# A change to a kernel

A Trainium2 kernel in raw Bass. Each change is traced through the code before it is run; then its result is given, and at the end why.

## The inputs

From the reference program:

~~~python
kernel_name = 'mk_gnn_resnorm_d4_gnn_r8_10e350'
~~~

The reference program's inputs, by name, type and shape:

~~~text
x: float32 [12500, 32]
src: int32 [200000]
dst: int32 [200000]
edge_attr_32: float32 [200000, 32]
edge_attr_4: float32 [200000, 4]
L0_gnn_beta1: float32 [1]
L0_gnn_beta2: float32 [1]
L0_gnn_beta3: float32 [1]
L1_gnn_W1: float32 [32, 64]
L1_gnn_b1: float32 [64]
L1_gnn_W2: float32 [64, 256]
L1_gnn_b2: float32 [256]
L1_gnn_si_w0: float32 [8, 8]
L1_gnn_si_w1: float32 [8, 8]
L2_gnn_lambda_max: float32 [1]
L2_gnn_cheb_W: float32 [96, 32]
L2_gnn_cheb_b: float32 [32]
L2_gnn_src_W: float32 [32, 32]
L2_gnn_src_b: float32 [32]
L2_gnn_dst_W: float32 [32, 32]
L2_gnn_dst_b: float32 [32]
L2_gnn_attn: float32 [1, 32]
L3_gnn_W_l_in: float32 [64, 32]
L3_gnn_b_l_in: float32 [64]
L3_gnn_W_r_in: float32 [64, 32]
L3_gnn_W_l_out: float32 [32, 64]
L3_gnn_b_l_out: float32 [32]
L3_gnn_W_r_out: float32 [32, 64]
~~~

## The kernel

This version passes the check below. Parts that the changes do not touch are left out, as marked.

~~~python
import concourse.bass as bass
from concourse import mybir
from contextlib import ExitStack, contextmanager
from itertools import count
F32 = mybir.dt.float32
BF16 = mybir.dt.bfloat16
I32 = mybir.dt.int32
ALU = mybir.AluOpType
ACT = mybir.ActivationFunctionType
AX = mybir.AxisListType
P = 128
N = 12500
E = 200000
D = 32
NT = (N + P - 1) // P
# ... lines 16 to 25 stand in the diff
G7, NG = 7, NT // 7
EPS_LN = 1e-5
EPS_NORM = 1e-12
MH = 64
def unique(nc, name):
    return f"{name}_{next(_names)}"
_names = count()
def sbuf(nc, name, shape, dt):
    return nc.sbuf_tensor(unique(nc, name), shape, dt)
def psum(nc, name, shape, dt):
    return nc.psum_tensor(unique(nc, name), shape, dt)
@contextmanager
def phase(nc, *names):
    with ExitStack() as stack:
        sems = [stack.enter_context(nc.semaphore(unique(nc, n))) for n in names]
        yield sems
        if sems:
            nums = sorted(s.num for s in sems)
            while nums:
                run = 1
                while run < len(nums) and nums[run] == nums[0] + run:
                    run += 1
                nc.gpsimd.dma_reset(range(nums[0], nums[0] + run))
                nc.gpsimd.sem_clear(range(nums[0], nums[0] + run))
                nums = nums[run:]
            nc.all_engine_barrier()
def over(ap, n, shape):
    return ap.unsqueeze(n).broadcast_to(shape)
def build(nc, A, out):
    ctx = ExitStack()
    with ctx:
        def sb(name, shape, dt=F32):
            return ctx.enter_context(sbuf(nc, name, shape, dt))
# ... lines 59 to 62 left out
        srcw = dram("srcw", (E + U, 1), I32)
        attw = dram("attw", (E + U, AW), F32)
        recs = dram("recs", (MAXU, P, RW), I32)
        ident = sb("ident", [P, P])
        tri = sb("tri", [P, P])
        onesq = sb("onesq", [P, P])
        iota16 = sb("iota16", [P, U])
        nid = sb("nid", [P, NT], I32)
        degf = sb("degf", [P, NT])
        startf = sb("startf", [P, NT])
# ... lines 73 to 87 stand in the diff
        s_attr = ctx.enter_context(nc.semaphore("attributes_copied"))
        def make_constants():
            with phase(nc, "iota_done", "const_loaded") as (iota_done, const_loaded), \
                    sbuf(nc, "io", [P, P], I32) as io, sbuf(nc, "pc", [P, 1], I32) as pc, \
                    sbuf(nc, "iof", [P, P], F32) as iof, sbuf(nc, "pcf", [P, 1], F32) as pcf, \
# ... lines 93 to 123 left out
        def count_and_order():
            CH = 16
            pe_ctx = ExitStack()
            with pe_ctx:
# ... lines 128 to 139 left out
                with phase(nc, "dst_loaded", "srcs_copied", "onehot", "used", "hist_zero", "iota_ready") as \
# ... lines 141 to 175 left out
                    def _(pe):
# ... lines 177 to 179 left out
                        with pe.Fori(0, EC // (2 * CH)) as it:
                            for h in range(2):
                                pe.wait_ge(onehot, 2 * it + h + 1)
                                pe.sem_inc(tally, 1)
                                for c in range(CH):
                                    last = nc.tensor.matmul(hist[:], ohh[:, h, c], ohl[:, h, c], start=False, stop=False)
# ... lines 186 to 290 left out
        def load_order():
            with ExitStack() as st:
# ... lines 293 to 296 left out
                ki = s2("ki", [P, NT], I32)
                nu = s2("nu", [P, NT])
                uf = s2("uf", [P, NT + 1])
# ... lines 300 to 302 left out
                with phase(nc, "order_loaded", "deg_ready", "transposed", "diag_ready", "spread") as \
# ... lines 304 to 308 left out
                    def _(dve):
# ... lines 310 to 318 left out
                        nc.vector.tensor_scalar(diag[:], ident[0:NT, 0:NT], kcol[:, 0:1], None, ALU.mult).then_inc(diag_ready, 1)
# ... lines 320 to 323 left out
                        dve.drain()
                        nc.vector.tensor_scalar(ki[:], ki[:], 4, None, ALU.logical_shift_right)
                        dve.drain()
                        nc.vector.tensor_scalar(nu[:], ki[:], 1.0, None, ALU.max)
                        nc.vector.memset(uf[:, 0:1], 0.0)
# ... lines 329 to 405 stand in the diff
                staged, free, got = sem[0:2], sem[2:4], sem[4:6]
                @block.vector
                def _(dve):
                    nc.vector.memset(xs[:], 0.0)
                    dve.drain()
                    with dve.Fori(0, NG // 2) as it:
# ... lines 412 to 414 left out
                        for h in range(2):
                            dve.wait_ge(got[h], 16 * G7 * (it + 1))
                            dve.sem_inc(tally, 1)
# ... lines 418 to 422 left out
                def _(pool):
                    with pool.Fori(0, NG // 2) as it:
                        for h in range(2):
                            pool.wait_ge(staged[h], it + 1)
                            pool.sem_inc(tally, 1)
                            for c in range(G7):
                                nc.gpsimd.indirect_dma_start(
                                    out=xs[:, h, c], out_offset=None, in_=A["x"],
                                    in_offset=bass.IndirectOffsetOnAxis(ap=ixs[:, h, c:c + 1], axis=0),
                                    bounds_check=N - 1, oob_is_err=False).then_inc(got[h], 16)
        def scatter_rows(dest, source, width, bound=None):
            with sbuf(nc, "ixs", [P, 2, G7], I32) as ixs, sbuf(nc, "rs", [P, 2, G7, width], F32) as rs, \
                    phase(nc, "staged0", "staged1", "free0", "free1", "stored0", "stored1") as sem, nc.Block() as block:
                staged, free, stored = sem[0:2], sem[2:4], sem[4:6]
                @block.scalar
                def _(act):
                    with act.Fori(0, NG // 2) as it:
                        for h in range(2):
                            act.wait_ge(free[h], it + 1)
                            act.sem_inc(tally, 1)
                            t0 = (2 * it + h) * G7
                            nc.scalar.copy(ixs[:, h], nid[:, bass.ds(t0, G7)]).then_inc(staged[h], 1)
                            nc.scalar.copy(rs[:, h], source[:, bass.ds(t0, G7), 0:width]).then_inc(staged[h], 1)
                @block.gpsimd
                def _(pool):
# ... lines 448 to 450 left out
                    with pool.Fori(0, NG // 2) as it:
                        for h in range(2):
                            pool.wait_ge(staged[h], 2 * it + 2)
                            pool.sem_inc(tally, 1)
                            for c in range(G7):
                                nc.gpsimd.indirect_dma_start(
                                    out=dest, out_offset=bass.IndirectOffsetOnAxis(ap=ixs[:, h, c:c + 1], axis=0),
                                    in_=rs[:, h, c], in_offset=None, **more).then_inc(stored[h], 16)
                        for h in range(2):
# ... lines 460 to 468 stand in the diff
            nk = pool.value_load(rec[0:1, h, R_NK:R_NK + 1], min_val=0, max_val=U)
            for c in range(U):
                with pool.If(nk > c):
                    nc.gpsimd.indirect_dma_start(out=g[:, h, c], out_offset=None, in_=table,
                                                 in_offset=bass.IndirectOffsetOnAxis(ap=rec[:, h, c:c + 1], axis=0)).then_inc(got, 16)
        def wait_rows(eng, h, it, full, got, total):
            eng.wait_ge(full, 16 * (it + 1))
            eng.sem_inc(tally, 1)
            t = eng.value_load(rec[0:1, h, R_TILE:R_TILE + 1], min_val=0, max_val=NT - 1)
            nk = eng.value_load(rec[0:1, h, R_NK:R_NK + 1], min_val=0, max_val=U)
            eng.reg_add(total[h], total[h], nk)
# ... lines 480 to 517 stand in the diff
                            sum_rows(dve, g[:, h], valid[:, h], t, h, valid, wp, red, D)
# ... lines 519 to 559 stand in the diff
                            logits(dve, h, over(mine, 1, [P, U, D]), wp[:, h], lg[:, h], valid[:, h])
                            dve.drain()
                            m_t = mx[:, bass.ds(t, 1)]
                            nc.vector.tensor_reduce(st[:, h, 3:4], lg[:, h], axis=AX.X, op=ALU.min)
                            nc.vector.tensor_copy(st[:, h, 0:1], m_t)
# ... lines 565 to 578 stand in the diff
            dve.drain()
            nc.vector.scalar_tensor_tensor(lg, lg, scale, valid, ALU.mult, ALU.add)
        def node_product(source, kin, weight, m, finish):
            with sbuf(nc, "stage", [P, G7, kin], F32) as stage, sbuf(nc, "xt", [kin, G7 * P], F32) as xt, \
                    psum(nc, "tp", [kin, 2, 4 * P], F32) as tp, psum(nc, "po", [P, 512], F32) as po, \
# ... lines 584 to 587 left out
                def _(act):
                    with act.Fori(0, NG) as i:
                        act.wait_ge(finished, i + 1)
                        act.sem_inc(tally, 1)
                        nc.scalar.copy(stage[:], source[:, bass.ds(i * G7, G7), :]).then_inc(staged, 1)
                        act.wait_ge(transposed, i + 1)
                        act.sem_inc(tally, 1)
# ... lines 595 to 598 left out
                def _(pe):
                    with pe.Fori(0, NG) as i:
                        pe.wait_ge(staged, i + 1)
                        pe.sem_inc(tally, 1)
                        for c in range(G7):
                            last = nc.tensor.transpose(tpf[:, c * P:(c + 1) * P], stage[:, c], ident[:])
                        last.then_inc(transposed, 1)
                        pe.wait_ge(copied, i + 1)
                        pe.sem_inc(tally, 1)
                        for c in range(G7):
                            last = nc.tensor.matmul(po[:, c * m:(c + 1) * m], xt[:, c * P:(c + 1) * P], weight, start=True, stop=True)
# ... lines 610 to 618 left out
        def with_sqrt(before, after, name="root"):
# ... lines 620 to 678 left out
        own = row[:, :, 0:D]
# ... lines 680 to 721 left out
        lin = big[:, 2 * NT * D:3 * NT * D].rearrange("p (t f) -> p t f", f=D)
        with ExitStack() as st:
            s2 = lambda n, sh, dt=F32: st.enter_context(sbuf(nc, n, sh, dt))
            selfw = s2("selfw", [D, D])
# ... lines 726 to 738 stand in the diff
                    sp.dma_start(selfw[0:8, 0:8], A["si_w0"]).then_inc(weights_loaded, 16)
                    for m in range(3):
                        for i in range(8):
                            sp.dma_start(selfw[8 + 3 * i + m:9 + 3 * i + m, 8 + 8 * m:16 + 8 * m], A["si_w1"][i:i + 1, :]).then_inc(weights_loaded, 16)
                    sp.dma_start(w1[:], A["W1"]).then_inc(weights_loaded, 16)
                    sp.dma_start(b1[:], A["b1"].rearrange("(a b) -> a b", b=1)).then_inc(weights_loaded, 16)
                    w2_in = A["W2"].rearrange("h (k c) -> h k c", k=4)
                    b2_in = A["b2"].rearrange("(z k c) -> z k c", z=1, k=4)
                    for k, of in enumerate((0, 3, 1, 2)):
                        sp.dma_start(w2[0:MH, k], w2_in[:, of]).then_inc(weights_loaded, 16)
                        sp.dma_start(w2[MH:MH + 1, k], b2_in[:, of]).then_inc(weights_loaded, 16)
                    sp.wait_ge(weights_loaded, 16 * (1 + 24 + 2 + 8))
# ... lines 751 to 859 left out
        with ExitStack() as st:
# ... lines 861 to 866 left out
            with phase(nc, "weights_loaded") as (weights_loaded,), nc.Block() as block:
                @block.sync
                def _(sp):
# ... lines 870 to 873 left out
                    sp.dma_start(wout[:, 0:D], A["W_l_out_T"]).then_inc(weights_loaded, 16)
                    sp.dma_start(wout[:, D:2 * D], A["W_r_out_T"]).then_inc(weights_loaded, 16)
                    sp.dma_start(bout[:], spread(A["b_l_out"], D)).then_inc(weights_loaded, 16)
                    sp.wait_ge(weights_loaded, 16 * 6)
# ... lines 878 to 896 left out
            def last_sum(dve):
                nc.vector.tensor_tensor(scratch, agg[:, :, 0:D], aux[:], ALU.add)
                dve.drain()
                nc.vector.tensor_tensor(scratch, scratch, x[:], ALU.add)
# ... lines 901 to 1041 stand in the diff
    "si_w0": "L1_gnn_si_w0", "si_w1": "L1_gnn_si_w1", "lambda_max": "L2_gnn_lambda_max", "cheb_W": "L2_gnn_cheb_W",
    "cheb_b": "L2_gnn_cheb_b", "src_W": "L2_gnn_src_W", "src_b": "L2_gnn_src_b", "dst_W": "L2_gnn_dst_W",
    "dst_b": "L2_gnn_dst_b", "attn": "L2_gnn_attn", "b_l_in": "L3_gnn_b_l_in", "b_l_out": "L3_gnn_b_l_out",
}
_TURNED = {"W_l_in_T": "L3_gnn_W_l_in", "W_r_in_T": "L3_gnn_W_r_in", "W_l_out_T": "L3_gnn_W_l_out", "W_r_out_T": "L3_gnn_W_r_out"}
# ... lines 1047 to 1060 left out
~~~

## The check

Each version is built for the chip and then run in the instruction-level simulator with its race detector on. The run must end, and the outputs must be finite and agree with the reference within bounds. A version can fail by a data race, a semaphore race, a deadlock, NaN or inf, wrong values, a read of memory that it has not written, or a refusal by the build. The simulator fills memory that was never written with NaN and refuses most reads of bytes that still belong to an earlier tile. The race detector takes semaphore waits and drains, with what follows from them, as order. Queue order serves between TensorE's matmuls and transposes, except in the row-tile case below; on another engine it does not order a compute instruction's write after an earlier compute instruction's read, whatever the distance. It also counts as data races, when nothing orders them, two engines on one PSUM bank and 32-partition quadrant, reads included; two matmuls from different row tiles of one tiling mode into one bank and quadrant; and two Pool instructions in which different Q7 cores both read or both write the same 16 partitions, the cores being counted from each operand's start partition. A wait on an engine's compute instruction covers its earlier compute instructions. Most reads of SBUF or PSUM bytes last written under another tensor's name are refused, padding included.

## Change 1, to the kernel above

~~~diff
--- before.py
+++ after.py
@@ -16,10 +16,11 @@
 NP = NT * P
 EP, EC = 125, E // 125
 U = 16
+B = 4
 W = D + 2
 ONE, RN = D, D + 1
 SPLIT = 64
-MAXU = NT + E // U + 2
+MAXU = NT + E // U + 6
 AW = 36
 R_BASE, R_NV, R_TILE, R_NK, RW = 16, 17, 18, 19, 20
 BIG = 1e30
@@ -73,15 +74,16 @@
         kmax = sb("kmax", [P, NT])
         tcol = sb("tcol", [P, NT], I32)
         ulim = sb("ulim", [P, NT + 1], I32)
-        ucnt = sb("ucnt", [P, 2], I32)
+        ulimf = sb("ulimf", [P, NT + 1])
+        ucnt = sb("ucnt", [P, 1], I32)
         x = sb("x", [P, NT, D])
         row = sb("row", [P, NT, W])
         agg = sb("agg", [P, NT, D + 1])
         aux = sb("aux", [P, NT, D])
         mx = sb("mx", [P, NT])
         small = sb("small", [P, 6, NT])
-        g = sb("g", [P, 2, U, W])
-        rec = sb("rec", [P, 2, RW], I32)
+        g = sb("g", [P, B, U, W])
+        rec = sb("rec", [P, B, RW], I32)
         big = sb("big", [P, NT * 96])
         negbeta = sb("negbeta", [P, 3])
         tally = ctx.enter_context(nc.semaphore("tally"))
@@ -329,77 +331,81 @@
                         dve.drain()
                         nc.vector.tensor_tensor_scan(uf[:, 1:NT + 1], nu[:], z1[:].broadcast_to([P, NT]), 0.0, ALU.add, ALU.add)
                         dve.drain()
+                        nc.vector.tensor_copy(ulimf[:], uf[:])
+                        nc.vector.tensor_scalar(ki[:, 0:1], uf[:, NT:NT + 1], float(B - 1), None, ALU.add)
+                        dve.drain()
+                        nc.vector.memset(uf[:, NT:NT + 1], float(1 << 20))
+                        nc.vector.tensor_scalar(ucnt[:], ki[:, 0:1], B.bit_length() - 1, None, ALU.logical_shift_right)
+                        dve.drain()
                         nc.vector.tensor_copy(ulim[:], uf[:])
-                        dve.drain()
-                        nc.vector.tensor_copy(ucnt[:, 0:1], ulim[:, NT:NT + 1])
-                        nc.vector.tensor_scalar(ki[:, 0:1], uf[:, NT:NT + 1], 1.0, None, ALU.add)
-                        dve.drain()
-                        nc.vector.tensor_scalar(ucnt[:, 1:2], ki[:, 0:1], 1, None, ALU.logical_shift_right)
                     @block.tensor
                     def _(pe):
                         pe.wait_ge(deg_ready, 1)
                         nc.tensor.transpose(tps[:], degf[:], ident[:]).then_inc(transposed, 1)
                         pe.wait_ge(diag_ready, 1)
                         nc.tensor.matmul(kps[:], onesq[0:NT, :], diag[:], start=True, stop=True).then_inc(spread, 1)
+        def groups(eng):
+            return eng.value_load(ucnt[0:1, 0:1], min_val=1, max_val=MAXU // B)
         def write_records():
-            with sbuf(nc, "k0", [P, 1], F32) as k0, sbuf(nc, "bi", [P, 1], I32) as bi, \
-                    sbuf(nc, "win", [P, U], I32) as win, sbuf(nc, "rb", [P, RW], I32) as rb, \
-                    sbuf(nc, "nv", [P, 1], F32) as nv, sbuf(nc, "vd", [P, U], F32) as vd, \
-                    phase(nc, "base_ready", "window", "rec_ready", "rec_stored") as (base_ready, window, rec_ready, rec_stored), \
+            with sbuf(nc, "k0", [P, B], F32) as k0, sbuf(nc, "bi", [P, B], I32) as bi, \
+                    sbuf(nc, "win", [P, B, U], I32) as win, sbuf(nc, "rb", [P, B, RW], I32) as rb, \
+                    sbuf(nc, "nv", [P, B], F32) as nv, sbuf(nc, "nk", [P, B], F32) as nk, \
+                    sbuf(nc, "vd", [P, B, U], F32) as vd, sbuf(nc, "uu", [P, B], F32) as uu, \
+                    phase(nc, "base_ready", "rec_ready", "rec_left", "rec_stored", "win0", "win1", "win2", "win3") as sem, \
                     nc.Block() as block:
+                base_ready, rec_ready, rec_left, rec_stored, window = sem[0], sem[1], sem[2], sem[3], sem[4:]
                 @block.vector
                 def _(dve):
-                    with dve.Fori(0, NT) as t:
-                        u0 = dve.value_load(ulim[0:1, bass.ds(t, 1)], min_val=0, max_val=MAXU)
-                        u1 = dve.value_load(ulim[0:1, bass.ds(t + 1, 1)], min_val=0, max_val=MAXU)
-                        nc.vector.memset(k0[:], 0.0)
-                        dve.drain()
-                        with dve.Fori(u0, u1) as u:
-                            nc.vector.tensor_scalar(bi[:], startf[:, bass.ds(t, 1)], k0[:, 0:1], float(E), ALU.add, ALU.min).then_inc(base_ready, 1)
-                            nc.vector.tensor_tensor(nv[:], degf[:, bass.ds(t, 1)], k0[:], ALU.subtract)
-                            dve.drain()
-                            nc.vector.tensor_scalar(vd[:], iota16[:], nv[:, 0:1], None, ALU.is_lt)
-                            dve.drain()
-                            dve.wait_ge(window, 16 * (u + 1))
-                            dve.wait_ge(rec_stored, u + 1)
-                            nc.vector.tensor_tensor(rb[:, 0:U], win[:], vd[:], ALU.mult)
-                            nc.vector.tensor_copy(rb[:, R_BASE:R_BASE + 1], bi[:])
-                            nc.vector.tensor_copy(rb[:, R_NV:R_NV + 1].bitcast(F32), nv[:])
-                            dve.drain()
-                            nc.vector.tensor_copy(rb[:, R_TILE:R_TILE + 1], tcol[:, bass.ds(t, 1)])
-                            nc.vector.tensor_scalar(nv[:], kmax[:, bass.ds(t, 1)], k0[:, 0:1], float(U), ALU.subtract, ALU.min)
-                            dve.drain()
-                            nc.vector.tensor_copy(rb[:, R_NK:R_NK + 1], nv[:])
-                            nc.vector.tensor_scalar(k0[:], k0[:], float(U), None, ALU.add)
-                            dve.drain().then_inc(rec_ready, 1)
-                    n = dve.value_load(ucnt[0:1, 0:1], min_val=1, max_val=MAXU - 1)
-                    dve.wait_ge(rec_stored, n + 1)
-                    dve.sem_inc(tally, 1)
-                    nc.vector.memset(rb[:], 0)
-                    dve.drain().then_inc(rec_ready, 1)
+                    nc.vector.tensor_copy(uu[:], iota16[:, 0:B])
+                    tile = dve.alloc_register(unique(nc, "tile"))
+                    dve.reg_mov(tile, 0)
+                    dve.drain()
+                    with dve.Fori(0, groups(dve)) as it:
+                        ts = []
+                        for b in range(B):
+                            last = dve.value_load(ulim[0:1, bass.ds(dve.snap(tile, min_val=0, max_val=NT - 1) + 1, 1)], min_val=0, max_val=1 << 20)
+                            with dve.If(last == it * B + b):
+                                dve.reg_add(tile, tile, 1)
+                            t = dve.snap(tile, min_val=0, max_val=NT - 1)
+                            ts.append(t)
+                            nc.vector.tensor_scalar(k0[:, b:b + 1], ulimf[:, bass.ds(t, 1)], uu[:, b:b + 1], -float(U), ALU.subtract, ALU.mult)
+                        dve.drain()
+                        nc.vector.tensor_scalar(uu[:], uu[:], float(B), None, ALU.add)
+                        for b, t in enumerate(ts):
+                            nc.vector.tensor_scalar(bi[:, b:b + 1], startf[:, bass.ds(t, 1)], k0[:, b:b + 1], float(E), ALU.add, ALU.min)
+                            dve.drain().then_inc(base_ready, 1)
+                            nc.vector.tensor_tensor(nv[:, b:b + 1], degf[:, bass.ds(t, 1)], k0[:, b:b + 1], ALU.subtract)
+                            nc.vector.tensor_scalar(nk[:, b:b + 1], kmax[:, bass.ds(t, 1)], k0[:, b:b + 1], float(U), ALU.subtract, ALU.min)
+                        dve.wait_ge(rec_left, it + 1)
+                        dve.sem_inc(tally, 1)
+                        for b, t in enumerate(ts):
+                            nc.vector.tensor_copy(rb[:, b, R_TILE:R_TILE + 1], tcol[:, bass.ds(t, 1)])
+                            nc.vector.tensor_scalar(vd[:, b], iota16[:], nv[:, b:b + 1], None, ALU.is_lt)
+                        nc.vector.tensor_copy(rb[:, :, R_BASE], bi[:])
+                        nc.vector.tensor_copy(rb[:, :, R_NV].bitcast(F32), nv[:])
+                        nc.vector.tensor_scalar(rb[:, :, R_NK], nk[:], 0.0, None, ALU.max)
+                        dve.drain()
+                        for b in range(B):
+                            dve.wait_ge(window[b], 16 * (it + 1))
+                            nc.vector.tensor_tensor(rb[:, b, 0:U], win[:, b], vd[:, b], ALU.mult)
+                        dve.drain().then_inc(rec_ready, 1)
+                    dve.free_register(tile)
                 @block.gpsimd
                 def _(pool):
-                    n = pool.value_load(ucnt[0:1, 0:1], min_val=1, max_val=MAXU - 1)
-                    with pool.Fori(0, n) as u:
-                        pool.wait_ge(base_ready, u + 1)
-                        pool.sem_inc(tally, 1)
-                        nc.gpsimd.indirect_dma_start(out=win[:], out_offset=None, in_=srcw,
-                                                     in_offset=bass.IndirectOffsetOnAxis(ap=bi[:, 0:1], axis=0)).then_inc(window, 16)
+                    with pool.Fori(0, groups(pool)) as it:
+                        for b in range(B):
+                            pool.wait_ge(base_ready, B * it + b + 1)
+                            pool.sem_inc(tally, 1)
+                            nc.gpsimd.indirect_dma_start(out=win[:, b], out_offset=None, in_=srcw,
+                                                         in_offset=bass.IndirectOffsetOnAxis(ap=bi[:, b:b + 1], axis=0)).then_inc(window[b], 16)
                 @block.sync
                 def _(sp):
-                    n = sp.value_load(ucnt[0:1, 0:1], min_val=1, max_val=MAXU - 1)
-                    sp.sem_inc(rec_stored, 1)
-                    with phase_sem("rec_dma") as rec_dma:
-                        with sp.Fori(0, n + 1) as u:
-                            sp.wait_ge(rec_ready, u + 1)
-                            sp.dma_start(recs[bass.ds(u, 1), :, :].rearrange("a p w -> p (a w)"), rb[:]).then_inc(rec_dma, 16)
-                            sp.wait_ge(rec_dma, 16 * (u + 1))
-                            sp.sem_inc(tally, 1)
-                            sp.sem_inc(rec_stored, 1)
-        @contextmanager
-        def phase_sem(name):
-            yield extra[name]
-        extra = {"rec_dma": ctx.enter_context(nc.semaphore("rec_dma"))}
+                    sp.sem_inc(rec_left, 1)
+                    with sp.Fori(0, groups(sp)) as it:
+                        sp.wait_ge(rec_ready, it + 1)
+                        sp.dma_start(recs[bass.ds(it * B, B), :, :].rearrange("u p w -> p u w"), rb[:]).then_inc(rec_stored, 16)
+                        sp.wait_ge(rec_stored, 16 * (it + 1))
+                        sp.sem_inc(rec_left, 1)
         def load_nodes():
             with sbuf(nc, "ixs", [P, 2, G7], I32) as ixs, sbuf(nc, "xs", [P, 2, G7, D], F32) as xs, \
                     phase(nc, "staged0", "staged1", "free0", "free1", "got0", "got1") as sem, nc.Block() as block:
@@ -460,9 +466,10 @@
                             pool.wait_ge(stored[h], 16 * G7 * (it + 1))
                             pool.sem_inc(tally, 1)
                             pool.sem_inc(free[h], 1)
+        NAMES = [f"{n}{b}" for n in ("full", "used", "got") for b in range(B)]
         def load_record(sp, it, h, full, used):
             sp.wait_ge(used, it + 1)
-            sp.dma_start(rec[:, h], recs[bass.ds(2 * it + h, 1), :, :].rearrange("a p w -> p (a w)")).then_inc(full, 16)
+            sp.dma_start(rec[:, h], recs[bass.ds(B * it + h, 1), :, :].rearrange("a p w -> p (a w)")).then_inc(full, 16)
         def gather_unit(pool, it, h, full, got):
             pool.wait_ge(full, 16 * (it + 1))
             pool.sem_inc(tally, 1)
@@ -480,38 +487,36 @@
             eng.wait_ge(got, eng.snap(total[h]) * 16)
             eng.sem_inc(tally, 1)
             return t
-        def pairs(eng):
-            return eng.value_load(ucnt[0:1, 1:2], min_val=1, max_val=MAXU // 2)
         def sum_rows(dve, values, keep, t, h, valid, wp, red, cols):
             nc.vector.tensor_tensor(wp[:, h, :, 0:cols], values[:, :, 0:cols], over(keep, 2, [P, U, cols]), ALU.mult)
             dve.drain()
             nc.vector.tensor_reduce(red[:, h, 0:cols], wp[:, h, :, 0:cols].rearrange("p c f -> p f c"), axis=AX.X, op=ALU.add)
             dve.drain()
         def gather_sum():
-            with sbuf(nc, "valid", [P, 2, U], F32) as valid, sbuf(nc, "wp", [P, 2, U, D + 1], F32) as wp, \
-                    sbuf(nc, "red", [P, 2, D + 1], F32) as red, \
-                    phase(nc, "full0", "full1", "used0", "used1", "got0", "got1") as sem, nc.Block() as block:
-                full, used, got = sem[0:2], sem[2:4], sem[4:6]
+            with sbuf(nc, "valid", [P, B, U], F32) as valid, sbuf(nc, "wp", [P, B, U, D + 1], F32) as wp, \
+                    sbuf(nc, "red", [P, B, D + 1], F32) as red, \
+                    phase(nc, *NAMES) as sem, nc.Block() as block:
+                full, used, got = sem[0:B], sem[B:2 * B], sem[2 * B:3 * B]
                 @block.sync
                 def _(sp):
-                    with sp.Fori(0, pairs(sp)) as it:
-                        for h in range(2):
+                    with sp.Fori(0, groups(sp)) as it:
+                        for h in range(B):
                             load_record(sp, it, h, full[h], used[h])
                 @block.gpsimd
                 def _(pool):
-                    with pool.Fori(0, pairs(pool)) as it:
-                        for h in range(2):
+                    with pool.Fori(0, groups(pool)) as it:
+                        for h in range(B):
                             gather_unit(pool, it, h, full[h], got[h])
                 @block.vector
                 def _(dve):
                     nc.vector.memset(agg[:], 0.0)
                     dve.drain()
-                    total = [dve.alloc_register(unique(nc, f"rows{h}")) for h in range(2)]
-                    for h in range(2):
+                    total = [dve.alloc_register(unique(nc, f"rows{h}")) for h in range(B)]
+                    for h in range(B):
                         dve.reg_mov(total[h], 0)
                         dve.sem_inc(used[h], 1)
-                    with dve.Fori(0, pairs(dve)) as it:
-                        for h in range(2):
+                    with dve.Fori(0, groups(dve)) as it:
+                        for h in range(B):
                             t = wait_rows(dve, h, it, full[h], got[h], total)
                             nc.vector.tensor_scalar(valid[:, h], iota16[:], rec[:, h, R_NV:R_NV + 1].bitcast(F32), None, ALU.is_lt)
                             dve.drain()
@@ -519,41 +524,41 @@
                             own = agg[:, bass.ds(t, 1), 0:D].rearrange("p a f -> p (a f)")
                             nc.vector.tensor_tensor(own, own, red[:, h, 0:D], ALU.add)
                             dve.drain().then_inc(used[h], 1)
-                    for h in range(2):
+                    for h in range(B):
                         dve.free_register(total[h])
         def gather_attend(logits):
-            with sbuf(nc, "valid", [P, 2, U], F32) as valid, sbuf(nc, "wp", [P, 2, U, D + 1], F32) as wp, \
-                    sbuf(nc, "red", [P, 2, D + 1], F32) as red, sbuf(nc, "lg", [P, 2, U], F32) as lg, \
-                    sbuf(nc, "pr", [P, 2, U], F32) as pr, sbuf(nc, "st", [P, 2, 4], F32) as st, \
-                    phase(nc, "full0", "full1", "used0", "used1", "got0", "got1", "logits", "exps") as sem, nc.Block() as block:
-                full, used, got, logits_ready, exps_ready = sem[0:2], sem[2:4], sem[4:6], sem[6], sem[7]
+            with sbuf(nc, "valid", [P, B, U], F32) as valid, sbuf(nc, "wp", [P, B, U, D + 1], F32) as wp, \
+                    sbuf(nc, "red", [P, B, D + 1], F32) as red, sbuf(nc, "lg", [P, B, U], F32) as lg, \
+                    sbuf(nc, "pr", [P, B, U], F32) as pr, sbuf(nc, "st", [P, B, 4], F32) as st, \
+                    phase(nc, *NAMES, "logits", "exps") as sem, nc.Block() as block:
+                full, used, got, logits_ready, exps_ready = sem[0:B], sem[B:2 * B], sem[2 * B:3 * B], sem[-2], sem[-1]
                 @block.sync
                 def _(sp):
-                    with sp.Fori(0, pairs(sp)) as it:
-                        for h in range(2):
+                    with sp.Fori(0, groups(sp)) as it:
+                        for h in range(B):
                             load_record(sp, it, h, full[h], used[h])
                 @block.gpsimd
                 def _(pool):
-                    with pool.Fori(0, pairs(pool)) as it:
-                        for h in range(2):
+                    with pool.Fori(0, groups(pool)) as it:
+                        for h in range(B):
                             gather_unit(pool, it, h, full[h], got[h])
                 @block.scalar
                 def _(act):
-                    with act.Fori(0, pairs(act)) as it:
-                        for h in range(2):
-                            act.wait_ge(logits_ready, 2 * it + h + 1)
+                    with act.Fori(0, groups(act)) as it:
+                        for h in range(B):
+                            act.wait_ge(logits_ready, B * it + h + 1)
                             act.sem_inc(tally, 1)
                             nc.scalar.activation(pr[:, h], lg[:, h], ACT.Exp, bias=st[:, h, 1:2], scale=-1.0)
                             nc.scalar.activation(st[:, h, 2:3], st[:, h, 0:1], ACT.Exp, bias=st[:, h, 1:2], scale=-1.0)
                             act.drain().then_inc(exps_ready, 1)
                 @block.vector
                 def _(dve):
-                    total = [dve.alloc_register(unique(nc, f"rows{h}")) for h in range(2)]
-                    for h in range(2):
+                    total = [dve.alloc_register(unique(nc, f"rows{h}")) for h in range(B)]
+                    for h in range(B):
                         dve.reg_mov(total[h], 0)
                         dve.sem_inc(used[h], 1)
-                    with dve.Fori(0, pairs(dve)) as it:
-                        for h in range(2):
+                    with dve.Fori(0, groups(dve)) as it:
+                        for h in range(B):
                             t = wait_rows(dve, h, it, full[h], got[h], total)
                             nc.vector.tensor_scalar(valid[:, h], iota16[:], rec[:, h, R_NV:R_NV + 1].bitcast(F32), None, ALU.is_lt)
                             mine = aux[:, bass.ds(t, 1), :].rearrange("p a f -> p (a f)")
@@ -565,14 +570,14 @@
                             dve.drain()
                             nc.vector.tensor_tensor(st[:, h, 1:2], st[:, h, 3:4], st[:, h, 0:1], ALU.min)
                             dve.drain().then_inc(logits_ready, 1)
-                            dve.wait_ge(exps_ready, 2 * it + h + 1)
+                            dve.wait_ge(exps_ready, B * it + h + 1)
                             dve.sem_inc(tally, 1)
                             nc.vector.tensor_copy(m_t, st[:, h, 1:2])
                             sum_rows(dve, g[:, h], pr[:, h], t, h, valid, wp, red, D + 1)
                             own = agg[:, bass.ds(t, 1), :].rearrange("p a f -> p (a f)")
                             nc.vector.scalar_tensor_tensor(own, own, st[:, h, 2:3], red[:, h, :], ALU.mult, ALU.add)
                             dve.drain().then_inc(used[h], 1)
-                    for h in range(2):
+                    for h in range(B):
                         dve.free_register(total[h])
         def masked(dve, lg, valid, scale):
             nc.vector.tensor_scalar(valid, valid, -BIG, BIG, ALU.mult, ALU.add)
@@ -726,13 +731,15 @@
             w1 = s2("w1", [D, MH])
             w2 = s2("w2", [MH + 1, 4, 64])
             b1 = s2("b1", [MH, 1])
-            ht = s2("ht", [MH + 1, 2, 512])
+            ht = s2("ht", [MH + 1, 4, 512])
             with phase(nc, "zeroed", "weights_loaded") as (zeroed, weights_loaded), nc.Block() as block:
                 @block.vector
                 def _(dve):
                     nc.vector.memset(selfw[:], 0.0)
                     nc.vector.memset(ht[MH:MH + 1], 1.0)
                     dve.drain().then_inc(zeroed, 1)
+                    dve.wait_ge(weights_loaded, 16 * (1 + 24 + 2 + 8))
+                    nc.vector.tensor_scalar(w2[:, 1], w2[:, 1], 1.0 / 3 ** 0.5, None, ALU.mult)
                 @block.sync
                 def _(sp):
                     sp.wait_ge(zeroed, 1)
@@ -901,141 +908,183 @@
             layer_norm(last_sum)
         scatter_rows(out, x, D, bound=N - 1)
 def edge_messages(nc, v):
-    tally = v["tally"]
-    P_ = P
-    g, rec, agg, iota16, attw, ident = v["g"], v["rec"], v["agg"], v["iota16"], v["attw"], v["ident"]
+    tally, g, rec, agg, iota16, attw, ident = (v[k] for k in ("tally", "g", "rec", "agg", "iota16", "attw", "ident"))
     w1, w2, b1, ht = v["w1"], v["w2"], v["b1"], v["ht"]
-    S4 = U // 4
+    groups, load_record, gather_unit, wait_rows = (v[k] for k in ("groups", "load_record", "gather_unit", "wait_rows"))
+    S = U // 4
+    w2f = w2[:].rearrange("h k c -> h (k c)")
     with ExitStack() as st:
         s2 = lambda n, sh, dt=F32: st.enter_context(sbuf(nc, n, sh, dt))
-        ea = s2("ea", [P, 2, U, AW])
-        valid = s2("valid1", [P, U])
-        gz = s2("gz", [P, U, D])
-        z = s2("z", [P, 2, 4, U, 2, 8])
-        vs = s2("vs", [P, U, 8, 3])
-        bs = s2("bs", [P, U, 8])
-        et = s2("et", [D, 512])
-        prod = s2("prod", [P, 4, 64, 8])
-        red = s2("red1", [P, D])
-        etp = st.enter_context(psum(nc, "etp", [D, 512], F32))
-        hps = st.enter_context(psum(nc, "hps", [MH, 512], F32))
+        ea = s2("ea", [P, B, U, AW])
+        valid = s2("valid", [P, U])
+        sh = s2("sh", [P, U, 4])
+        zz = s2("zz", [P, U, 24])
+        v0 = s2("v0", [P, 3, U, 8])
+        vm = s2("vm", [P, U, 8, 3])
+        et = s2("et", [D, 2, 512])
+        p1 = s2("p1", [P, 4, 24, 8])
+        p2 = s2("p2", [P, 3, 32, 8])
+        t1 = s2("t1", [P, U, 8])
+        tm = s2("tm", [P, 3, U, 8])
+        part = s2("part", [P, S + 1, D])
+        red = s2("red", [P, D])
+        etp = st.enter_context(psum(nc, "etp", [D, 2, 512], F32))
+        hps = st.enter_context(psum(nc, "hps", [MH, 2, 512], F32))
         wps = st.enter_context(psum(nc, "wps", [P, 2, 4, 256], F32))
-        names = ("full0", "full1", "used0", "used1", "got0", "got1", "attr0", "attr1",
-                 "turned", "turned_copied", "hidden", "hidden_relu", "weights", "weights_used")
+        names = v["NAMES"] + [f"attr{b}" for b in range(B)] + \
+            ["turned", "turned_copied", "hidden", "hidden_relu", "weights", "weights_used"]
         with phase(nc, *names) as sem, nc.Block() as block:
-            full, used, got, attr = sem[0:2], sem[2:4], sem[4:6], sem[6:8]
-            turned, turned_copied, hidden, hidden_relu, weights, weights_used = sem[8:]
+            full, used, got, attr = (sem[B * k:B * (k + 1)] for k in range(4))
+            turned, turned_copied, hidden, hidden_relu, weights, weights_used = sem[4 * B:]
             @block.sync
             def _(sp):
-                with sp.Fori(0, v["pairs"](sp)) as it:
-                    for h in range(2):
-                        v["load_record"](sp, it, h, full[h], used[h])
+                with sp.Fori(0, groups(sp)) as it:
+                    for h in range(B):
+                        load_record(sp, it, h, full[h], used[h])
             @block.gpsimd
             def _(pool):
-                with pool.Fori(0, v["pairs"](pool)) as it:
-                    for h in range(2):
+                with pool.Fori(0, groups(pool)) as it:
+                    for h in range(B):
                         pool.wait_ge(full[h], 16 * (it + 1))
                         pool.sem_inc(tally, 1)
                         nc.gpsimd.indirect_dma_start(out=ea[:, h].rearrange("p a b -> p (a b)"), out_offset=None, in_=attw,
                                                      in_offset=bass.IndirectOffsetOnAxis(ap=rec[:, h, R_BASE:R_BASE + 1], axis=0)).then_inc(attr[h], 16)
-                        v["gather_unit"](pool, it, h, full[h], got[h])
+                        gather_unit(pool, it, h, full[h], got[h])
             @block.tensor
             def _(pe):
-                with pe.Fori(0, v["pairs"](pe)) as it:
-                    for h in range(2):
+                def turn(nk, h, s, n):
+                    with pe.If(nk > 4 * s):
+                        pe.wait_ge(turned_copied, n + 1)
+                        pe.sem_inc(tally, 1)
+                        for c in range(4):
+                            last = nc.tensor.transpose(etp[:, s % 2, c * P:(c + 1) * P], ea[:, h, 4 * s + c, 0:D], ident[:])
+                        last.then_inc(turned, 1)
+                    with pe.Else():
+                        pe.drain().then_inc(turned, 1)
+                def hide(nk, s, n):
+                    with pe.If(nk > 4 * s):
+                        pe.wait_ge(turned_copied, n + 3)
+                        pe.wait_ge(hidden_relu, n + 1)
+                        nc.tensor.matmul(hps[:, s % 2], w1[:], et[:, s % 2], start=True, stop=True).then_inc(hidden, 1)
+                    with pe.Else():
+                        pe.drain().then_inc(hidden, 1)
+                def weigh(nk, s, n):
+                    with pe.If(nk > 4 * s):
+                        pe.wait_ge(hidden_relu, n + 3)
+                        pe.wait_ge(weights_used, n + 1)
+                        for c in range(4):
+                            last = nc.tensor.matmul(wps[:, s % 2, c], ht[:, s, c * P:(c + 1) * P], w2f, start=True, stop=True)
+                        last.then_inc(weights, 1)
+                    with pe.Else():
+                        pe.drain().then_inc(weights, 1)
+                pe.sem_inc(hidden, 2)
+                pe.sem_inc(weights, 4)
+                with pe.Fori(0, groups(pe)) as it:
+                    for h in range(B):
                         pe.wait_ge(attr[h], 16 * (it + 1))
                         pe.sem_inc(tally, 1)
                         nk = pe.value_load(rec[0:1, h, R_NK:R_NK + 1], min_val=0, max_val=U)
-                        for s in range(S4):
-                            n = it * 2 * S4 + h * S4 + s
-                            with pe.If(nk > 4 * s):
-                                for c in range(4):
-                                    last = nc.tensor.transpose(etp[:, c * P:(c + 1) * P], ea[:, h, 4 * s + c, 0:D], ident[:])
-                                last.then_inc(turned, 1)
-                                pe.wait_ge(turned_copied, n + 1)
-                                nc.tensor.matmul(hps[:], w1[:], et[:], start=True, stop=True).then_inc(hidden, 1)
-                                pe.wait_ge(hidden_relu, n + 1)
-                                pe.wait_ge(weights_used, n + 1)
-                                pe.sem_inc(tally, 1)
-                                for c in range(4):
-                                    last = nc.tensor.matmul(wps[:, s % 2, c], ht[:, s % 2, c * P:(c + 1) * P],
-                                                            w2[:].rearrange("h k c -> h (k c)"), start=True, stop=True)
-                                last.then_inc(weights, 1)
-                            with pe.Else():
-                                pe.drain().then_inc(turned, 1)
-                                pe.drain().then_inc(hidden, 1)
-                                pe.drain().then_inc(weights, 1)
+                        n = S * (B * it + h)
+                        turn(nk, h, 0, n)
+                        for s in range(1, S):
+                            turn(nk, h, s, n + s)
+                            hide(nk, s - 1, n + s - 1)
+                        hide(nk, S - 1, n + S - 1)
+                        for s in range(S):
+                            weigh(nk, s, n + s)
             @block.scalar
             def _(act):
-                with act.Fori(0, v["pairs"](act)) as it:
-                    for h in range(2):
+                def copy(nk, s, n):
+                    act.wait_ge(turned, n + 1)
+                    act.wait_ge(hidden, n + 1)
+                    act.sem_inc(tally, 1)
+                    with act.If(nk > 4 * s):
+                        nc.scalar.copy(et[:, s % 2], etp[:, s % 2]).then_inc(turned_copied, 1)
+                    with act.Else():
+                        act.drain().then_inc(turned_copied, 1)
+                def relu(nk, s, n):
+                    act.wait_ge(hidden, n + 3)
+                    act.wait_ge(weights, n + 1)
+                    act.sem_inc(tally, 1)
+                    with act.If(nk > 4 * s):
+                        nc.scalar.activation(ht[0:MH, s], hps[:, s % 2], ACT.Relu, bias=b1[:, 0:1]).then_inc(hidden_relu, 1)
+                    with act.Else():
+                        act.drain().then_inc(hidden_relu, 1)
+                act.sem_inc(turned_copied, 2)
+                act.sem_inc(hidden_relu, 2)
+                with act.Fori(0, groups(act)) as it:
+                    for h in range(B):
                         act.wait_ge(full[h], 16 * (it + 1))
                         act.sem_inc(tally, 1)
                         nk = act.value_load(rec[0:1, h, R_NK:R_NK + 1], min_val=0, max_val=U)
-                        for s in range(S4):
-                            n = it * 2 * S4 + h * S4 + s
-                            act.wait_ge(turned, n + 1)
-                            act.sem_inc(tally, 1)
-                            with act.If(nk > 4 * s):
-                                nc.scalar.copy(et[:], etp[:]).then_inc(turned_copied, 1)
-                                act.wait_ge(hidden, n + 1)
-                                nc.scalar.activation(ht[0:MH, s % 2], hps[:], ACT.Relu, bias=b1[:, 0:1]).then_inc(hidden_relu, 1)
-                            with act.Else():
-                                act.drain().then_inc(turned_copied, 1)
-                                act.drain().then_inc(hidden_relu, 1)
+                        n = S * (B * it + h)
+                        copy(nk, 0, n)
+                        for s in range(1, S):
+                            copy(nk, s, n + s)
+                            relu(nk, s - 1, n + s - 1)
+                        relu(nk, S - 1, n + S - 1)
             @block.vector
             def _(dve):
                 nc.vector.memset(agg[:], 0.0)
-                dve.drain()
-                total = [dve.alloc_register(unique(nc, f"rows{h}")) for h in range(2)]
-                for h in range(2):
+                nc.vector.memset(t1[:], 0.0)
+                dve.drain()
+                total = [dve.alloc_register(unique(nc, f"rows{h}")) for h in range(B)]
+                for h in range(B):
                     dve.reg_mov(total[h], 0)
                     dve.sem_inc(used[h], 1)
                 dve.sem_inc(weights_used, 2)
-                with dve.Fori(0, v["pairs"](dve)) as it:
-                    for h in range(2):
-                        t = v["wait_rows"](dve, h, it, full[h], got[h], total)
+                with dve.Fori(0, groups(dve)) as it:
+                    for h in range(B):
+                        t = wait_rows(dve, h, it, full[h], got[h], total)
                         nk = dve.value_load(rec[0:1, h, R_NK:R_NK + 1], min_val=0, max_val=U)
                         nc.vector.tensor_scalar(valid[:], iota16[:], rec[:, h, R_NV:R_NV + 1].bitcast(F32), None, ALU.is_lt)
-                        dve.drain()
-                        nc.vector.tensor_tensor(gz[:], g[:, h, :, 0:D], over(valid[:], 2, [P, U, D]), ALU.mult)
                         dve.wait_ge(attr[h], 16 * (it + 1))
                         dve.sem_inc(tally, 1)
                         dve.drain()
-                        sh = lambda m: over(ea[:, h, :, D + m], 2, [P, U, 8])
-                        vec = gz[:, :, 8:D].rearrange("p c (i m) -> p c i m", m=3)
-                        nc.vector.tensor_tensor(z[:, h, 0, :, 0], gz[:, :, 0:8], sh(0), ALU.mult)
-                        for m in range(3):
-                            nc.vector.tensor_tensor(z[:, h, 1 + m, :, 0], gz[:, :, 0:8], sh(1 + m), ALU.mult)
-                            nc.vector.tensor_tensor(z[:, h, 1 + m, :, 1], vec[:, :, :, m], sh(0), ALU.mult)
-                            nc.vector.tensor_tensor(vs[:, :, :, m], vec[:, :, :, m], sh(1 + m), ALU.mult)
-                        dve.drain()
-                        nc.vector.tensor_reduce(bs[:], vs[:], axis=AX.X, op=ALU.add)
-                        dve.drain()
-                        nc.vector.tensor_scalar(z[:, h, 0, :, 1], bs[:], 1.0 / 3 ** 0.5, None, ALU.mult)
-                        dve.drain()
-                        own = agg[:, bass.ds(t, 1), 0:D].rearrange("p a f -> p (a f)")
-                        for s in range(S4):
-                            n = it * 2 * S4 + h * S4 + s
-                            dve.wait_ge(weights, n + 1)
+                        nc.vector.tensor_tensor(sh[:], ea[:, h, :, D:D + 4], over(valid[:], 2, [P, U, 4]), ALU.mult)
+                        nc.vector.tensor_copy(zz[:, :, 16:24], g[:, h, :, 0:8])
+                        nc.vector.memset(part[:], 0.0)
+                        dve.drain()
+                        vec = g[:, h, :, 8:D].rearrange("p c (i m) -> p c i m", m=3)
+                        nc.vector.tensor_tensor(vm[:], vec, over(sh[:, :, 1:4], 2, [P, U, 8, 3]), ALU.mult)
+                        nc.vector.tensor_tensor(v0[:].rearrange("p m c i -> p c i m"), vec,
+                                                sh[:, :, 0:1].unsqueeze(3).broadcast_to([P, U, 8, 3]), ALU.mult)
+                        nc.vector.tensor_tensor(zz[:, :, 0:8], g[:, h, :, 0:8], over(sh[:, :, 0], 2, [P, U, 8]), ALU.mult)
+                        dve.drain()
+                        nc.vector.tensor_reduce(zz[:, :, 8:16], vm[:], axis=AX.X, op=ALU.add)
+                        dve.drain()
+                        for s in range(S):
+                            n = S * (B * it + h) + s
+                            dve.wait_ge(weights, n + 5)
                             dve.sem_inc(tally, 1)
                             with dve.If(nk > 4 * s):
-                                for q in range(4):
-                                    zq = z[:, h, q, 4 * s:4 * s + 4].rearrange("p c j i -> p c (j i)")
-                                    k0 = 0 if q == 0 else 128
-                                    wq = wps[:, s % 2, :, k0:k0 + 128].rearrange("p c (j o) -> p c j o", o=8)
-                                    nc.vector.tensor_tensor(prod[:, q].rearrange("p (c j) o -> p c j o", c=4), wq,
-                                                            over(zq, 3, [P, 4, 16, 8]), ALU.mult)
+                                c4 = slice(4 * s, 4 * s + 4)
+                                nc.vector.tensor_tensor(p1[:], wps[:, s % 2, :, 0:192].rearrange("p c (r o) -> p c r o", o=8),
+                                                        over(zz[:, c4], 3, [P, 4, 24, 8]), ALU.mult)
+                                for m in range(3):
+                                    nc.vector.tensor_tensor(p2[:, m].rearrange("p (c i) o -> p c i o", c=4),
+                                                            wps[:, s % 2, :, 192:256].rearrange("p c (i o) -> p c i o", o=8),
+                                                            over(v0[:, m, c4], 3, [P, 4, 8, 8]), ALU.mult)
                                 dve.drain().then_inc(weights_used, 1)
-                                nc.vector.tensor_reduce(red[:].rearrange("p (q o) -> p q o", q=4),
-                                                        prod[:].rearrange("p q r o -> p q o r"), axis=AX.X, op=ALU.add)
-                                dve.drain()
-                                nc.vector.tensor_tensor(own, own, red[:], ALU.add)
-                                dve.drain()
+                                nc.vector.tensor_reduce(part[:, s, 0:8], p1[:, :, 0:16].rearrange("p c r o -> p o c r"), axis=AX.XY, op=ALU.add)
+                                nc.vector.tensor_reduce(t1[:, c4], p1[:, :, 16:24].rearrange("p c i o -> p c o i"), axis=AX.X, op=ALU.add)
+                                nc.vector.tensor_reduce(part[:, s, 8:D].rearrange("p (m o) -> p m o", m=3),
+                                                        p2[:].rearrange("p m r o -> p m o r"), axis=AX.X, op=ALU.add)
                             with dve.Else():
                                 dve.drain().then_inc(weights_used, 1)
+                        dve.drain()
+                        for m in range(3):
+                            nc.vector.tensor_tensor(tm[:, m], t1[:], over(sh[:, :, 1 + m], 2, [P, U, 8]), ALU.mult)
+                        dve.drain()
+                        nc.vector.tensor_reduce(part[:, S, 8:D].rearrange("p (m o) -> p m o", m=3),
+                                                tm[:].rearrange("p m c o -> p m o c"), axis=AX.X, op=ALU.add)
+                        dve.drain()
+                        nc.vector.tensor_reduce(red[:], part[:].rearrange("p s f -> p f s"), axis=AX.X, op=ALU.add)
+                        dve.drain()
+                        own = agg[:, bass.ds(t, 1), 0:D].rearrange("p a f -> p (a f)")
+                        nc.vector.tensor_tensor(own, own, red[:], ALU.add)
                         dve.drain().then_inc(used[h], 1)
-                for h in range(2):
+                for h in range(B):
                     dve.free_register(total[h])
 _PLAIN = {
     "x": "x", "src": "src", "dst": "dst", "W1": "L1_gnn_W1", "b1": "L1_gnn_b1", "W2": "L1_gnn_W2", "b2": "L1_gnn_b2",
~~~

### Trace

1. Hunks in order.
 - Constants: `B = 4`, MAXU = 98 + 12500 + 6 = 12604.
 - Buffers: adds `ulimf`; `ucnt` is [P,1]; `g` and `rec` have four slots.
 - `load_order`: `ucnt` becomes ceil(units/4), and `ulim[NT]` becomes 2^20.
 - `write_records`: rewritten by groups of four, with a `tile` register and semaphores `base_ready`, `rec_ready`, `rec_left`, `rec_stored`, `window[b]`.
 - `gather_sum`, `gather_attend`, `load_record`: 2 becomes B.
 - Weights: `ht` has four slots, and `w2[:, 1]` is scaled on Vector.
 - `edge_messages`: new pipeline; `etp` and `hps` double-buffered; new `zz`, `sh`, `v0`, `vm`, `p1`, `p2`, `t1`, `tm`, `part`.

2. `load_order`. `ulimf` is copied from `uf`, then a drain, then `memset(uf[:, NT:NT + 1], ...)`, so that read and write are ordered. `ki[:, 0:1]` = units + 3, drain, shift by `B.bit_length() - 1` = 2. Nine units give 12 >> 2 = 3 groups. `ulim` is copied after a drain. Correct.

3. Does the tile register follow the units? Every tile has at least one unit because `nu` is a max with 1, so one conditional step per unit suffices. With ulim = 0, 2, 3: u=0 and u=1 leave tile 0; at u=2, `last` is 2 and tile becomes 1. On the last tile `last` is 2^20, never met, so the tile stays 97. Padding units get k0 beyond kmax, so nk is clipped by `max` with 0. k0 = (ulimf - u) * -16 = 16(u - ulimf), right. The last store covers `recs` up to 4 * groups, at most 12604. In bounds.

4. `write_records` handshakes. Pool trip `it`, slot b waits `base_ready` 4it+b+1, given by a drain after `bi[:, b]`. The next `bi` write follows Vector's wait on `window[b]` 16(it+1), so the offset has been consumed. `rb` is rewritten after `rec_left` it+1, which SP raises after its DMA wait. Closed.

5. Inside one trip on Vector: `nv[:, b:b+1]` and `nk[:, b:b+1]` are written after `dve.drain().then_inc(base_ready, 1)`. For b=0,1,2 the next b's drain follows. For b=3 none follows: next come `dve.wait_ge(rec_left, it + 1)`, four tile copies, and `vd[:, b]` with `nv[:, b:b + 1]` as pointer scalar; then `rb[:, :, R_NV]` reads `nv` and `rb[:, :, R_NK]` reads `nk`. `rec_left` comes from SP, whose previous increment depends only on the previous trip, so it orders nothing here. The Vector page of the Trainium skill says its automatic DRAIN does not make same-engine read-after-write safe, though one intervening Vector op was measured to remove the stale read; here seven instructions or so stand between `nv[:, 3]` and its `vd` read. The check's stated rule names write-after-read, so this place is suspicious but not certain.

6. Group kernels. `full`, `used`, `got` are slices of four; SP waits `used[h]` it+1 with an initial 1. ACT and Vector counts go 4it+h+1. Consistent for it=0,h=0 (1), it=5,h=2 (23) and the last.

7. PSUM. `etp` is 2 banks, `hps` 2, `wps` 2*4*256*4 = 8 KiB = 4 banks: exactly 8. Each slot s % 2 owns whole banks. `node_product` scopes its own tensors. SBUF growth is some tens of KiB at most over persistent tensors near 105 KiB; far from the limit.

8. PE/ACT counts. `turn(n)` waits turned_copied n+1 with initial 2: copy n-2 done, same bank. `hide(n)` waits n+3: copy n done; hidden_relu n+1: relu n-2 done. `weigh(n)` waits relu n and weights_used n+1: Vector n-2 done. ACT `copy(n)` needs turn n and hide n-2; `relu(n)` needs hide n and, with initial weights 4, weigh n-4, matching four `ht` slots. Vector waits weights n+5: weigh n done. First record: turn0, turn1, hide0 (copy0), turn2 (copy0), hide1 (copy1), turn3, hide2 (relu0), hide3, weigh0. ACT: copy0, copy1, relu0, copy2 needs hide0. No cycle. Each of these semaphores but `tally` is raised by one engine.

9. Can ACT's `value_load` of `rec` meet SP's reload? For nk ≥ 1, `hide` of s=0 waits ACT's copy, and `weights` then orders Vector and `used`. With nk=0 PE skips all waits in `turn`, `hide` and `weigh`, but the padding units lie in the last group, which no reload follows. A tile whose kmax is 0 is not expected with degree about 16. Closed for this path.

10. Masking. Skipped `t1` columns hold older finite values (memset first) and are multiplied by `sh`, zero where `valid` is zero. `v0`, `zz[0:8]` and `zz[8:16]` all carry `sh`. The w2 columns: block k=1 holds the dot-product path, and it takes the 1/sqrt(3). Each weight path lands in 0:8 or 8:32 as before. The initial memset of `g` is left out; it needed finiteness before too.

11. Vector's s loop: does anything order reuse of `p1` and `p2`? They have one slot each. Trip s=0 (nk > 4):
 - `tensor_tensor(p1[:], wps[...], ...)` and three writes of `p2[:, m]`;
 - `dve.drain().then_inc(weights_used, 1)`;
 - `tensor_reduce(part[:, s, 0:8], p1...)`, `tensor_reduce(t1[:, c4], p1...)`, `tensor_reduce(part[:, s, 8:D]..., p2...)`.
 The If ends there. Trip s=1: `dve.wait_ge(weights, n + 5)`, `dve.sem_inc(tally, 1)`, then `tensor_tensor(p1[:], ...)` overwrites all of p1, followed by the p2 writes. No drain lies between the reduces' reads and these writes; the old code had two drains after its reduce.

12. Could the `weights` wait carry the order? At trip n+1 it is met by weigh n+1, which waits weights_used ≥ n+2. With the initial 2 that is Vector drains 0..n-1. The drain of trip n comes before trip n's reduces, and n-1's earlier still. Even the newest `weights_used` increment cannot cover those reads. The sequencer's `sem_inc` and branch wait for no datapath instruction by what is printed. The check says queue order on this engine does not order a write after an earlier read, whatever the distance. So p1 and p2 are rewritten unordered with their reads, for every record with nk > 4, which average degree 16 guarantees.

13. Remaining Vector writes: `part` memset follows the prior record's drain; `vm`, `v0`, `zz`, `sh`, `tm`, `red` each have a drain after their last read. Operand shapes stay within three free dims, PSUM inputs number one per instruction, and Pool touches no PSUM.

14. Weighing: counts, values and space hold. The unordered reuse of `p1` and `p2` holds on every schedule; the `nv[:, 3]`/`nk[:, 3]` reads in `write_records` are a possible earlier report of the same class. The forecast is a data race. It could still pass if the builder's If inserts a drain, which nothing printed shows.

Verdict before the run: it fails with a data race (chance of passing: 14 in 100).

### Result

The version failed with a data race.

~~~text
RaceCondition: Single-core race (core 0)
READ(nv_89) without proper synchronization with prior op WRITE(nv_89) which is DVE instruction #308, but this READ is only synchronized with DVE instructions through #307.
Prior Instruction I-729 : DVE TensorTensor out=[dt.float32@nv_89_set+3:[[4, 128], [1, 1]]] in=[dt.float32@degf_5_set:R[DVE_tmp_730][[98, 128], [1, 1]], dt.float32@k0_85_set+3:[[4, 128], [1, 1]]] op=AluOpType.subtract 
Current Instruction I-754 : DVE TensorScalarPtr out=[dt.float32@vd_91_set+48:[[64, 128], [1, 16]]] in=[dt.float32@iota16_3_set:[[16, 128], [1, 16]], dt.float32@nv_89_set+3:[[4, 128], [1, 1]]] op0=AluOpType.is_lt reverse0=False op1=AluOpType.bypass reverse1=False apply_transpose=False is_tensor_scalar_addr=False is_scalar_tensor_tensor=False is_tensor_tensor_scan=False negate_second_output=False 
~~~

## Trying a fix

Step 5 found this fault: DVE instruction #308 is the last subtract into `nv_89` at offset 3, and the `is_lt` into `vd_91` at offset 48 is synchronized only through #307. A drain must stand before slot 3 of `nv` and `nk` is read. The same missing order, found in step 11 for `p1` and `p2`, is mended too.

~~~diff
--- before.py
+++ after.py
@@ -377,4 +377,5 @@
                             nc.vector.tensor_tensor(nv[:, b:b + 1], degf[:, bass.ds(t, 1)], k0[:, b:b + 1], ALU.subtract)
                             nc.vector.tensor_scalar(nk[:, b:b + 1], kmax[:, bass.ds(t, 1)], k0[:, b:b + 1], float(U), ALU.subtract, ALU.min)
+                        dve.drain()
                         dve.wait_ge(rec_left, it + 1)
                         dve.sem_inc(tally, 1)
@@ -1071,4 +1072,5 @@
                                 nc.vector.tensor_reduce(part[:, s, 8:D].rearrange("p (m o) -> p m o", m=3),
                                                         p2[:].rearrange("p m r o -> p m o r"), axis=AX.X, op=ALU.add)
+                                dve.drain()
                             with dve.Else():
                                 dve.drain().then_inc(weights_used, 1)
~~~

The first drain completes the writes of `nv[:, 3:4]` and `nk[:, 3:4]` before the record is filled; the second completes the three reduces before the next trip rewrites `p1` and `p2`. Neither raises a semaphore, so all counts and buffer sizes stay. The remaining risk is a fault in the new edge pipeline or in left-out lines that the first report hid, such as the end of the weight block or an operand shape. A pass is more likely than not. Chance of passing: 77 in 100.

The patched version passed the check.

The pass confirms that the `nv` report is gone and that no further fault showed. It does not isolate the second drain, since both went in together, and it settles nothing about the chip. The patch cures the fault in both places and keeps the change. "A drain must stand" is too strong: a wait on a semaphore raised by the second of the two writes, or by a later Vector compute instruction, would also order them. The forecast's risk in left-out lines did not materialize.

## Why change 1 failed

The check takes waits and drains as order, not distance in Vector's queue, and that holds for a read after a write too. Before the change, `write_records` had a `dve.drain()` between the `nv` write and the `vd` read. For `p1` and `p2` the check's rule on a write after an earlier read decides; the old code had drains after its reduce. The Trainium skill's Vector page measured that one intervening instruction removes the stale scalar read. Eight stand between the `nv` pair, so a trn2 chip would likely read the right value (not run).

The trace in hindsight. The forecast leaned first on a different race, `p1` and `p2`; the reported pair was found in step 5 but ranked second.

Step 5, "seven instructions or so stand between": there are eight, one `nk` write, four tile copies and three `vd` writes.

Step 5, "suspicious but not certain", and step 14, "a possible earlier report": neither a wait nor a drain covers this write, so the race is certain. It is also met first, `write_records` being what fills the `recs` that the edge kernels load.

The `p1`/`p2` reuse of steps 11 and 12 recounts correctly, and the patched version closes it with a `dve.drain()` after the reduces. That the checker would report it is likely, but no run had the first drain without the second. Step 10 left the memset of `g` to unprinted lines.

To carry over. When a loop body whose drain stands before its last writes is followed by a second loop that reads them, check the final pass separately: earlier passes borrow the next pass's drain, and a wait on another engine's older progress does not replace it.
